# A change to a kernel

A Trainium2 kernel in raw Bass. Each change is traced through the code before it is run; then its result is given, and at the end why.

## The inputs

The reference program's inputs, by name, type and shape:

~~~text
x: float32 [4, 128, 128]
ctx_1024: float32 [4, 2048, 128]
mask_BxS2_if0: int32 [4, 2048]
mask_1x1xSxS2_ik0: int32 [1, 1, 128, 2048]
L0_xattn_Wk: float32 [128, 128]
L0_xattn_bk: float32 [128]
L0_xattn_Wv: float32 [128, 128]
L0_xattn_bv: float32 [128]
L0_xattn_Wq: float32 [128, 128]
L0_xattn_bq: float32 [128]
L0_xattn_Woff: float32 [80, 128]
L0_xattn_boff: float32 [80]
L0_xattn_Wo: float32 [128, 128]
L0_xattn_bo: float32 [128]
L0_attn_Wq: float32 [128, 128]
L0_attn_Wk: float32 [128, 128]
L0_attn_Wv: float32 [128, 128]
L0_attn_Wo: float32 [128, 128]
L0_attn_gn_weight: float32 [128]
L0_attn_gn_bias: float32 [128]
L0_ffn_Wg: float32 [8, 128]
L0_ffn_W1: float32 [8, 512, 128]
L0_ffn_b1: float32 [8, 512]
L0_ffn_Wo: float32 [128, 256]
L0_ffn_bo: float32 [128]
L1_xattn_Wq: float32 [128, 128]
L1_xattn_bq: float32 [128]
L1_xattn_Wk: float32 [128, 128]
L1_xattn_bk: float32 [128]
L1_xattn_Wv: float32 [128, 128]
L1_xattn_bv: float32 [128]
L1_xattn_Wo: float32 [128, 128]
L1_xattn_bo: float32 [128]
L1_attn_attention_mask: bool [2, 256]
L1_attn_ln1_w: float32 [128]
L1_attn_ln1_b: float32 [128]
L1_attn_ln2_w: float32 [128]
L1_attn_ln2_b: float32 [128]
L1_attn_conv_w: float32 [128, 2]
L1_attn_Wq: float32 [128, 64]
L1_attn_Wk: float32 [128, 64]
L1_attn_Wv: float32 [128, 128]
L1_attn_Wg: float32 [128, 128]
L1_attn_Wout: float32 [128, 128]
L1_attn_router_w: float32 [16, 8, 2]
L1_attn_w1: float32 [128, 352]
L1_attn_w3: float32 [128, 352]
L1_attn_w2: float32 [352, 128]
L1_ffn_router_w: float32 [8, 128]
L1_ffn_w1: float32 [8, 128, 512]
L1_ffn_w2: float32 [8, 512, 128]
~~~

## The kernel

This version passes the check below. Parts that the changes do not touch are left out, as marked.

~~~python
from contextlib import ExitStack
import concourse.bass as bass
import numpy as np
from concourse import mybir
F32 = mybir.dt.float32
BF16 = mybir.dt.bfloat16
I32 = mybir.dt.int32
ALU = mybir.AluOpType
ACT = mybir.ActivationFunctionType
AX = mybir.AxisListType
P = 128
B = 4
D = 128
S2 = 2048
H = 16
HD = D // H
NK = 5
E1 = H * NK
QL = 32
NE = 8
# ... lines 21 to 28 left out
TOK = B * P
UNITS = 8
STEPS = UNITS * NK
LEAD = 17
REACH = 31.4
WARM = 13
# ... lines 35 to 38 left out
def constants():
# ... lines 40 to 47 left out
    spot = np.ones((P, P), np.float32)
# ... lines 49 to 52 left out
    fit = np.stack([np.where(rr < 60, np.float32(S2) / np.float32(S2 - 1), 1.0), -1.0 * (term >= 1), -1.0 * (term >= 2)], 1)
# ... lines 54 to 57 left out
    mid = np.where(rr[:, None] < 60, 64 * hf[:, None] + jq // QL * QL + 14.96, odd)
# ... lines 59 to 86 left out
    c["c_rows"] = np.concatenate([t.reshape(-1), tri.reshape(-1)]).astype(np.float32)[None]
# ... lines 88 to 98 stand in the diff
COLS = {n: i for i, n in enumerate(
    ["bq", "gn_w", "gn_b", "x_bq", "x_bk", "eps", "ln1_w", "ln1_b", "conv0", "conv1", "ln2_w", "ln2_b"])}
B1COL = len(COLS)
NCOLS = B1COL + NE * 4
def layouts(i):
    f = lambda n: np.asarray(i[n])
    a = {}
# ... lines 106 to 111 stand in the diff
    wv = f("L0_xattn_Wv").T.reshape(D, H, 1, HD)
    wkv = np.concatenate([wk, wv], 2).reshape(D, 2 * D)
# ... lines 114 to 129 left out
    a["w_f1"] = f("L1_ffn_w1").transpose(1, 0, 2).reshape(D, NE * HID1)
# ... lines 131 to 137 stand in the diff
            f("L1_attn_ln2_w"), f("L1_attn_ln2_b")]
    a["cols"] = np.concatenate([np.stack(cols, 1), f("L0_ffn_b1").reshape(NE * 4, P).T], 1)
    a.update(constants())
    return {k: np.ascontiguousarray(v) for k, v in a.items()}
STAGES = "ABCDEF"
def program(nc, t, out):
    ctx = ExitStack()
    with ctx:
        def sb(name, shape, dt=F32):
            return ctx.enter_context(nc.sbuf_tensor(name, shape, dt))
        def sem(name):
            return ctx.enter_context(nc.semaphore(name))
# ... lines 150 to 156 left out
        pos = sb("pos_sb", [P, S2 // P])
        head16 = sb("head16_sb", [P, H])
# ... lines 159 to 165 stand in the diff
        RSTD = sb("RSTD", [P, B])
# ... lines 167 to 172 stand in the diff
        row = lambda n: rows[:, ROWS[n]]
        col = lambda n: cols[:, COLS[n]:COLS[n] + 1]
        w_a = sb("w_a_sb", [P, 3 * 256])
        wq, woff = w_a[:, 0:D], w_a[:, D:384].rearrange("p (g n) -> p g n", g=4)
        wkv, wo = w_a[:, 384:640], w_a[:, 640:768]
        w_b = sb("w_b_sb", [P, 6 * D])
        w_c = sb("w_c_sb", [P, 8 + 2 * D])
        w_d = sb("w_d_sb", [P, 4 * D])
# ... lines 181 to 193 left out
        SCR = sb("SCR", [P, 5120])
        before_b = room(SCR, 5120)
        KVW = sb("KVW", [P, 2 * B, H, 2, 2 * HD])
# ... lines 197 to 199 left out
        refc, fit, rest1, rest2 = place[:, 0:4], place[:, 4:5], place[:, 5:6], place[:, 6:7]
        loc, mid, pick = place[:, 7:71], place[:, 71:135], place[:, 135:155]
        QpT = before_b([P, TOK])
        Qq = before_b([P, 2, H, 2, HD])
# ... lines 204 to 212 stand in the diff
        SEL = SELH[:, 0:20 * P].rearrange("p (e m) -> p e m", e=20)
        spot = SELH[:, 20 * P:21 * P]
# ... lines 215 to 219 left out
        WIN = first([P, B, 160])
        TAIL = first([P, B, P])
        DEV = first([P, 4, 256])
# ... lines 223 to 249 left out
        after = room(KEEP, 5120)
        w_c1 = later([P, NE * 2 * HID0])
        after_c = room(w_c1, 4096)
        after_a = room(SCR, 5120)
# ... lines 254 to 258 left out
        SCOF = sb("SCO", [P, B * H * NK])[:, :]
        SCO = SCOF.rearrange("p (a g n k) -> p a g n k", a=2, g=4, n=8)
        GSCO = SCOF.rearrange("p (b h k) -> p b h k", b=B, h=H)
        VSF = keep([P, B * H * NK * HD])
        VS = VSF.rearrange("p (a g n d k) -> p a g n d k", a=2, g=4, n=8, d=HD)
# ... lines 264 to 266 left out
        CT = sb("CT", [P, B, D])
        CTA = CT[:, :, :].rearrange("p (a f) n -> p a f n", a=2)
        CTT = sb("CTT", [P, TOK])
# ... lines 270 to 277 left out
        qT = after([P, B, P])
# ... lines 279 to 289 left out
        PR = sb("PR", [P, B, NE])
# ... lines 291 to 306 left out
        MN = sb("MN", [P, B, H])
# ... lines 308 to 313 stand in the diff
        MIX = sb("MIX", [P, 4])
        QK = after_a([P, B, 2, 64])
# ... lines 316 to 318 left out
        GS = after_c([P, B, D])
        LGT = sb("LGT", [P, 2, B, H])
# ... lines 321 to 327 stand in the diff
        OQ = after_c([P, B, D])
        HF = room(decay[:, :, :].rearrange("p h t -> p (h t)"), 2048)([P, 3, TOK])
        BK = ctx.enter_context(nc.psum_tensor("BK", [P, 8, 512], F32))
        bank = lambda i: BK[:, i, :]
        loads = {n: sem("in_" + n) for n in (
            "x", "ident", "rows", "crows", "cols", "w_q", "w_a", "win", "tail", "pos", "sel", "w_b", "w_c",
            "w_c1", "w_d", "w_e", "w_f1", "w_f2", "decay", "flags")}
        dve_chain = sem("dve_chain")
        act_chain = sem("act_chain")
        pool_chain = sem("pool_chain")
        ln_var, ln_rstd, ln_xhat = sem("ln_var"), sem("ln_rstd"), sem("ln_xhat")
        ln_xT_ps, ln_xT = sem("ln_xT_ps"), sem("ln_xT")
# ... lines 340 to 346 stand in the diff
        a_z, a_exp, a_dev, a_sco, a_soft, a_mix, a_ctx = (sem("a_" + n) for n in ("z", "exp", "dev", "sco", "soft", "mix", "ctx"))
        ctx_ready, ctxT_ps, ctxT_ready, proj_ps = (sem(n) for n in ("ctx_ready", "ctxT_ps", "ctxT_ready", "proj_ps"))
        xb_ready, x_ready = sem("xb_ready"), sem("x_ready")
        b_qk_ps, b_v_ps, b_rot, b_v = (sem("b_" + n) for n in ("qk_ps", "v_ps", "rot", "v"))
# ... lines 351 to 355 left out
        d_mb, d_q_ps, d_q, d_blk, d_s_ps, d_mx, d_mn, d_exp = (
            sem("d_" + n) for n in ("mb", "q_ps", "q", "blk", "s_ps", "mx", "mn", "exp"))
        d_pT_ps, d_pT, d_pT2, d_o_ps, d_om = (sem("d_" + n) for n in ("pT_ps", "pT", "pT2", "o_ps", "om"))
# ... lines 359 to 362 left out
        flag_rows, flag_sum, flag_a, flag_d = (sem("flag_" + n) for n in ("rows", "sum", "a", "d"))
# ... lines 364 to 366 left out
        ga_ge, ga_d_ps, ga_abs, ga_w, ga_samp, ga_add, ga_exp, ga_ctx = (
            sem("ga_" + n) for n in ("ge", "d_ps", "abs", "w", "samp", "add", "exp", "ctx"))
        ga_zero = sem("ga_zero")
        gd_in, gd_mask, gd_m0, gd_kv_ps, gd_k, gd_v = (sem("gd_" + n) for n in ("in", "mask", "m0", "kv_ps", "k", "v"))
        gd_q, gd_s_ps, gd_chain, gd_neg, gd_exp, gd_tr, gd_p, gd_o_ps, gd_o, gd_oT_ps, gd_oT = (
# ... lines 372 to 380 stand in the diff
            done = len([q for q in before if (q in "CF") == (before[-1] in "CF")])
            if before[-1] in "CF":
                eng.wait_ge(e_sum, 2 * NE * done - 1 + half)
            else:
                eng.wait_ge(x_ready, 2 * done - 1 + half)
# ... lines 386 to 396 left out
        def vcopy(act, v):
            act.wait_ge(a_prod, v + 1)
            act.activation(VS[:, v // 4, v % 4].rearrange("p n d k -> p n d k"),
# ... lines 400 to 406 stand in the diff
        hbank = lambda u: bank(HBANKS[u % 6])
# ... lines 408 to 410 left out
        def _(sp):
# ... lines 412 to 424 stand in the diff
            load(head16[:, :], t["c_head16"], "flags")
            load(mtail[:, :], t["mask_q"][:, S2 - P:S2], "flags")
# ... lines 427 to 458 left out
        def _(pool):
            chain = [0]
            def settle(ins):
# ... lines 462 to 469 stand in the diff
            def power(n):
                for h in range(2):
# ... lines 472 to 507 stand in the diff
                    power(LN_C if s == "C" else LN_F)
                if s == "D":
                    pool.wait_ge(b_o_ps, 4)
                    pool.wait_ge(kd_ready, 1)
                    for b in range(B):
                        pool.tensor_tensor(QB[:, 0, 4 * b:4 * b + 4, :], kTd[:, b, :].unsqueeze(1).to_broadcast([P, 4, P]),
                                           head[:, :].unsqueeze(2).to_broadcast([P, 4, P]), ALU.mult).then_inc(d_blk, 1)
# ... lines 515 to 517 left out
                    pool.memset(own(ONEH[:, :, :]), 1.0).then_inc(d_blk, 1)
# ... lines 519 to 530 stand in the diff
                    q2 = Q2[:, :, :, :].rearrange("p b a n -> p (b a n)")
# ... lines 532 to 541 left out
        def _(act):
            chain = [0]
            def settle(ins):
                chain[0] += 1
                ins.then_inc(act_chain, 1)
                act.wait_ge(act_chain, chain[0])
# ... lines 548 to 584 stand in the diff
                        if v >= 4:
                            act.wait_ge(a_tr_ps, v - 3)
                        act.activation(SK[:, v % 4, :, 64 * i:64 * i + 64].rearrange("p k (j q) -> p j k q", j=2),
                                       bank(sample_bank(n))[:, 0:2 * NK * QL].rearrange("p (j k q) -> p j k q", j=2, k=NK),
                                       ACT.Copy).then_inc(a_sk, 1)
                    def exponentials(w):
# ... lines 591 to 597 stand in the diff
                        if v >= 2 and k == 0:
# ... lines 599 to 606 stand in the diff
# ... lines 607 to 614 left out
                    with act.If(flagged(act, flag_a, FAI)):
                        with act.Fori(0, B * (S2 // P) * E1) as n:
                            act.wait_ge(ga_d_ps, n + 2)
# ... lines 618 to 624 stand in the diff
                    act.activation(wv_mid[:, :], BK[:, 4, 0:D], ACT.Copy).then_inc(b_v, 1)
                    tail()
                    norm_T(LN_B, 7)
                    act.wait_ge(b_v_ps, 2)
                    act.activation(own(VZ), bank(4).rearrange("p (i j d) -> p i j d", i=16, j=4), ACT.Copy).then_inc(b_v, 1)
# ... lines 630 to 678 left out
                    def turned(b):
                        for g in (0, 2):
                            n = 4 * b + g
                            act.wait_ge(d_pT_ps, n + 1)
                            if b >= 2 and g == 0:
                                act.wait_ge(d_o_ps, b - 1)
                            act.activation(PT[:, b % 2, 4 * g:4 * g + 4, :], bank(4), ACT.Copy).then_inc(d_pT, 1)
# ... lines 686 to 731 left out
        def _(dve):
            chain = [0]
            def settle(ins):
                chain[0] += 1
                ins.then_inc(dve_chain, 1)
                dve.wait_ge(dve_chain, chain[0])
# ... lines 738 to 774 left out
            def mixing_weights():
# ... lines 776 to 778 left out
# ... lines 779 to 795 stand in the diff
                shape[axis] = n
                return v.to_broadcast(shape)
            dve.memset(KVW[0:64, :, :, 1, :], 0.0)
            dve.wait_ge(loads["x"], 16)
# ... lines 800 to 805 left out
            def tail():
                dve.wait_ge(loads["flags"], 80)
# ... lines 808 to 811 left out
# ... lines 812 to 818 stand in the diff
                dve.wait_ge(flag_sum, 2)
                dve.tensor_copy(FDI[:, :], BK[0:1, 0, 0:1]).then_inc(flag_d, 1)
            for s in STAGES:
                if s == "A":
# ... lines 823 to 829 left out
                    def split(g):
                        settle(dve.tensor_scalar(YW, Y[:, g, :], 0.0, -1.0, ALU.is_lt, ALU.mult))
                        settle(dve.scalar_tensor_tensor(out=IX, in0=Y[:, g, :], scalar=fit, in1=YW, op0=ALU.mult, op1=ALU.add))
                        settle(dve.tensor_copy(HI, IX))
                        settle(dve.scalar_tensor_tensor(out=REM, in0=HI, scalar=rest1, in1=IX, op0=ALU.mult, op1=ALU.add))
                        settle(dve.tensor_copy(MD, REM))
                        dve.scalar_tensor_tensor(out=R[:, g, :], in0=MD, scalar=rest2, in1=REM, op0=ALU.mult, op1=ALU.add)\
                           .then_inc(a_r, 1)
                    settle(positions(0))
# ... lines 839 to 855 stand in the diff
                        dve.wait_ge(loads["flags"], 64)
                        settle(dve.tensor_reduce(FLA[:, 0:1], MKB[:, :, :], AX.XY, ALU.max, apply_absolute_value=True))
# ... lines 858 to 870 stand in the diff
                    def soften(w, step):
                        a, g = w // 2, 2 * (w % 2)
                        z = SCO[:, a, g:g + 2].rearrange("p g n k -> p (g n) k")
                        m1, m2 = (v[:, :, :].rearrange("p b h -> p (b h)")[:, 16 * w:16 * w + 16] for v in (SM1, SM2))
                        if step == 0:
                            dve.wait_ge(a_sco, 2 * w + 2)
                            dve.tensor_reduce(m1, z, AX.X, ALU.min).then_inc(a_soft, 1)
                        if step == 1:
                            dve.wait_ge(a_soft, 4 * w + 1)
                            dve.tensor_tensor(z, z, over(m1, NK, 2), ALU.subtract).then_inc(a_z, 1)
                        if step == 2:
                            dve.wait_ge(a_exp, w + 1)
                            dve.tensor_reduce(m1, z, AX.X, ALU.add).then_inc(a_soft, 1)
                        if step == 3:
                            dve.wait_ge(a_soft, 4 * w + 2)
                            dve.reciprocal(m2, m1).then_inc(a_soft, 1)
                        if step == 4:
# ... lines 888 to 899 stand in the diff
                                    ins = dve.tensor_reduce(CTA[:, a, f, 32 * i:32 * i + 32].rearrange("p (h d) -> p h d", h=4),
                                                            VS[:, a, i].rearrange("p (h f) d k -> p f h d k", f=2)[:, f],
                                                            AX.X, ALU.add)
# ... lines 903 to 920 stand in the diff
                            score(v - 2)
                        if v >= 3 and v % 2 and k in (1, 2):
                            soften((v - 3) // 2, k - 1)
                        if v >= 4 and v % 2 == 0 and k < 3:
# ... lines 925 to 936 stand in the diff
# ... lines 937 to 972 left out
                                dve.tensor_tensor(GKV, BK[:, 7, 0:2 * D], row("bkv"), ALU.add).then_inc(ga_kv, 1)
# ... lines 974 to 1017 left out
                        for a in range(2):
                            ins = dve.tensor_copy(GU[:, 256 * a:256 * a + 256].rearrange("p (f c n) -> p f c n", f=2, c=2),
                                                  bank(6)[:, 256 * a:256 * a + 256].rearrange("p (c f n) -> p f c n", f=2, c=2))
# ... lines 1021 to 1028 stand in the diff
                    norm(LN_B, X, XH)
                    dve.wait_ge(loads["decay"], 64)
# ... lines 1031 to 1058 left out
                if s in "CF":
# ... lines 1060 to 1071 left out
                    other, own = over(PR[:, :, :], NE, 2), over(PR[:, :, :], NE, 3)
# ... lines 1073 to 1079 stand in the diff
                    settle(dve.tensor_reduce(RK[:, :, :], CMP[:, :, :, :], AX.X, ALU.add))
# ... lines 1081 to 1091 left out
                            ins = dve.scalar_tensor_tensor(out=X[:, b, :], in0=row("ff_bo"), scalar=S1[:, b:b + 1],
                                                           in1=X[:, b, :], op0=ALU.mult, op1=ALU.add)
# ... lines 1094 to 1124 left out
                if s == "D":
# ... lines 1126 to 1140 left out
                    def turned(b, g):
                        dve.wait_ge(d_pT_ps, 4 * b + g + 1)
                        if b >= 2 and g == 1:
                            dve.wait_ge(d_o_ps, b - 1)
                        dve.tensor_copy(PT[:, b % 2, 4 * g:4 * g + 4, :], bank(5).rearrange("p (h t) -> p h t", h=4)).then_inc(d_pT2, 1)
# ... lines 1146 to 1167 left out
                    with dve.If(flagged(dve, flag_d, FDI)):
# ... lines 1169 to 1176 left out
                        with dve.Fori(0, B) as b:
# ... lines 1178 to 1199 left out
                                                  None, ALU.mult).then_inc(gd_o, 1)
# ... lines 1201 to 1208 stand in the diff
                    dve.wait_ge(ln_xT_ps, xT_count(LN_E))
# ... lines 1210 to 1289 left out
        def _(pe):
# ... lines 1291 to 1299 left out
            def stay_warm(bk, n=WARM):
                for _ in range(n):
                    pe.matmul(BK[:, bk, 0:P], ident[:, :], ident[:, :], start=True, stop=True)
            def project(w, banks=(7, 5)):
                for b in range(B):
# ... lines 1305 to 1312 stand in the diff
                                   ident[:, :])
            ins.then_inc(ln_xT_ps, 1)
            def tail():
                pe.wait_ge(loads["w_d"], 16)
# ... lines 1317 to 1322 left out
            for s in STAGES:
                if s == "A":
                    def half_of(v, a, f):
# ... lines 1326 to 1354 stand in the diff
                        a, g = v // 4, v % 4
# ... lines 1356 to 1362 stand in the diff
                        ins.then_inc(a_ix_ps, 1)
# ... lines 1364 to 1380 left out
                    def back(v):
                        pe.wait_ge(a_sk, 2 * v + 2)
                        if v:
                            pe.wait_ge(a_vs, v)
                            pe.wait_ge(a_prod, v)
                        else:
                            pe.wait_ge(a_qq, 1)
                            pe.wait_ge(kvw_ready, 4)
# ... lines 1389 to 1394 stand in the diff
                    pe.wait_ge(a_sel, 1)
# ... lines 1396 to 1417 stand in the diff
                        pe.wait_ge(ga_once, 1)
                        pe.matmul(BK[:, 0, 0:B], ones[:, :], GSM[:, 3, :], start=True, stop=True).then_inc(ga_once_ps, 1)
# ... lines 1420 to 1445 left out
                        for i in range(4):
# ... lines 1447 to 1455 stand in the diff
                    pe.wait_ge(proj_ps, 2)
# ... lines 1457 to 1551 left out
                if s == "D":
# ... lines 1553 to 1604 left out
                    with pe.If(flagged(pe, flag_d, FDI)):
# ... lines 1606 to 1608 left out
                        with pe.Fori(0, B) as b:
# ... lines 1610 to 1637 left out
# ... lines 1638 to 1645 stand in the diff
                    pe.wait_ge(ln_xT, xT_count(LN_E))
                    pe.wait_ge(loads["w_e"], 64)
                    pe.wait_ge(l_mix, 1)
                    for b in range(B):
                        ins = pe.matmul(BK[:, b, 0:WE_O], XT[:, b * P:(b + 1) * P], w_e[:, 0:WE_O], start=True, stop=True)
# ... lines 1651 to 1657 stand in the diff
                    pe.wait_ge(ln_xT, xT_count(LN_E2))
                    for j, (o, w) in enumerate(FFT):
                        for c in range(2):
                            bk = j if c == 0 else (3, 4, 6)[j]
# ... lines 1662 to 1682 left out
~~~

## The check

Each version is built for the chip and then run in the instruction-level simulator with its race detector on. The run must end, and the outputs must be finite and agree with the reference within bounds. A version can fail by a data race, a semaphore race, a deadlock, NaN or inf, wrong values, a read of memory that it has not written, or a refusal by the build. The simulator fills memory that was never written with NaN and refuses most reads of bytes that still belong to an earlier tile. The race detector takes semaphore waits and drains, with what follows from them, as order. Queue order serves between TensorE's matmuls and transposes, except in the row-tile case below; on another engine it does not order a compute instruction's write after an earlier compute instruction's read, whatever the distance. It also counts as data races, when nothing orders them, two engines on one PSUM bank and 32-partition quadrant, reads included; two matmuls from different row tiles of one tiling mode into one bank and quadrant; and two Pool instructions in which different Q7 cores both read or both write the same 16 partitions, the cores being counted from each operand's start partition. A wait on an engine's compute instruction covers its earlier compute instructions. Most reads of SBUF or PSUM bytes last written under another tensor's name are refused, padding included.

## Change 1, to the kernel above

~~~diff
--- before.py
+++ after.py
@@ -88,11 +88,11 @@
     return c
 ROWS = {}
 _at = 0
-for _n, _w in (("bkv", 256), ("bq", D), ("bo", D), ("ff_bo", D), ("x_bv", D), ("x_bo", D), ("rw", 2 * D)):
+for _n, _w in (("bkv", 256), ("bq", D), ("bo", D), ("x_bo", D), ("ff_bo", D), ("x_bv", D), ("rw", 2 * D)):
     ROWS[_n] = slice(_at, _at + _w)
     _at += _w
 NROWS = _at
-EARLY = ROWS["bo"].stop
+EARLY = ROWS["x_bo"].stop
 ROPE1 = slice(0, 1024)
 BEFORE = slice(1024, 1088)
 WE_R, WE_G, WE_O, WE_FF = 256, 288, 416, 544
@@ -106,6 +106,8 @@
     a["x"] = f("x").transpose(1, 0, 2)
     ctxT = f("ctx_1024").transpose(2, 0, 1)
     a["ctxT"] = ctxT
+    a["win"] = np.concatenate([ctxT[:, :, S2 - LEAD:], ctxT[:, :, 0:160 - LEAD]], 2)
+    a["tail"] = ctxT[:, :, S2 - P:]
     a["mask_b"] = f("mask_BxS2_if0").astype(np.int32)
     a["mask_q"] = f("mask_1x1xSxS2_ik0")[0, 0].astype(np.int32)
     wk = f("L0_xattn_Wk").T.reshape(D, H, 1, HD)
@@ -131,7 +133,7 @@
     a["w_f2"] = f("L1_ffn_w2").reshape(NE, 4, P, D).transpose(2, 0, 1, 3).reshape(P, NE * 4 * D)
     bkv = np.concatenate([f("L0_xattn_bk").reshape(H, 1, HD), f("L0_xattn_bv").reshape(H, 1, HD)], 1)
     cw = f("L1_attn_conv_w").T
-    a["rows"] = np.concatenate([bkv.reshape(-1), f("L0_xattn_bq"), f("L0_xattn_bo"), f("L0_ffn_bo"), f("L1_xattn_bv"), f("L1_xattn_bo"),
+    a["rows"] = np.concatenate([bkv.reshape(-1), f("L0_xattn_bq"), f("L0_xattn_bo"), f("L1_xattn_bo"), f("L0_ffn_bo"), f("L1_xattn_bv"),
                                 f("L1_attn_router_w").transpose(2, 0, 1).reshape(-1)])[None]
     cols = [f("L0_xattn_bq"), f("L0_attn_gn_weight"), f("L0_attn_gn_bias"), f("L1_xattn_bq"), f("L1_xattn_bk"),
             np.full(D, EPS, np.float32), f("L1_attn_ln1_w"), f("L1_attn_ln1_b"), cw[0], cw[1],
@@ -159,7 +161,6 @@
         X = sb("X", [P, B, D])
         XH = sb("XH", [P, B, D])
         XT = sb("XT", [P, TOK])
-        XB = sb("XB", [P, B, D])
         STAT = sb("STAT", [P, B, 6])
         MV = sb("MV", [P, B, 2])
         VE = sb("VE", [P, B])
@@ -167,6 +168,7 @@
         MHALF = sb("MHALF", [P, B])
         ident = sb("ident", [P, P])
         rows = sb("rows_sb", [P, NROWS])
+        bias_row = sb("bias_row", [1, EARLY])
         crows = sb("crows_sb", [P, 1088])
         cols = sb("cols_sb", [P, NCOLS])
         head = sb("head_sb", [P, 4])
@@ -204,9 +206,8 @@
         Y = before_b([P, 4, 256])
         by_b = lambda v: v.rearrange("p (b n) -> p b n", b=B)
         YW, IX, REM = before_b([P, 256]), before_b([P, 256]), before_b([P, 256])
-        YW2, IX2, REM2 = before_b([P, 256]), before_b([P, 256]), before_b([P, 256])
-        BFS = before_b([P, 512]).bitcast(BF16)
-        HI, MD, HI2, MD2 = (BFS[:, 256 * i:256 * i + 256] for i in range(4))
+        BFS = before_b([P, 256]).bitcast(BF16)
+        HI, MD = BFS[:, 0:256], BFS[:, 256:512]
         R = sb("R", [P, 4, 256], BF16)
         SELR = sb("SELR", [P, 2048])
         SELH = SELR[:, :].bitcast(BF16)
@@ -308,6 +309,7 @@
         ones = sb("ones", [P, P])
         VMD = after([P, 16, P])
         XN = after_c([P, B, D])
+        XB = after_c([P, B, D])
         HT = after_c([P, TOK])
         VEX = sb("VEX", [P, B])
         RSTDX = sb("RSTDX", [P, B])
@@ -321,7 +323,7 @@
         LGE = sb("LGE", [P, 2, B, H])
         PDT = after_a([P, 10, 64])
         NS = after_a([P, B, H])
-        OH = sb("OH", [P, B, H])
+        OH = after_a([P, B, H])
         SMM = after_a([P, 10, H])
         DT = after_a([P, 10, H])
         OO = after_c([P, B, D])
@@ -340,7 +342,7 @@
         consts_ready = sem("consts_ready")
         kvw_ps, kvw_ready = sem("kvw_ps"), sem("kvw_ready")
         kd_ps, kd_ready, vd_ready = sem("kd_ps"), sem("kd_ready"), sem("vd_ready")
-        a_q_ps, a_qT, a_qq, a_off_ps, a_y, a_r, a_r2 = (sem("a_" + n) for n in ("q_ps", "qT", "qq", "off_ps", "y", "r", "r2"))
+        a_q_ps, a_qT, a_qq, a_off_ps, a_y, a_r = (sem("a_" + n) for n in ("q_ps", "qT", "qq", "off_ps", "y", "r"))
         a_sel = sem("a_sel")
         a_ix_ps, a_abs, a_w = sem("a_ix_ps"), sem("a_abs"), sem("a_w")
         a_samp_ps, a_sk, a_tr_ps, a_prod, a_vs = (sem("a_" + n) for n in ("samp_ps", "sk", "tr_ps", "prod", "vs"))
@@ -372,9 +374,8 @@
             sem("gd_" + n) for n in ("q", "s_ps", "chain", "neg", "exp", "tr", "p", "o_ps", "o", "oT_ps", "oT"))
         stored = sem("stored")
         PROJ = "ABDE"
-        BIASED = "ADE"
+        BIASED = "E"
         FFNS = "CF"
-        CTXT = "AE"
         nx = {s: i for i, s in enumerate(STAGES)}
         def stages_done(eng, n, half=1):
             before = STAGES[:n]
@@ -400,7 +401,7 @@
                            transposed_unit()[:, :, :, HD:2 * HD].rearrange("p k n d -> p n d k"), ACT.Copy).then_inc(a_vs, 1)
         sbank = lambda t: bank((0, 1, 2, 7)[t % 4])
         off_at = lambda g: bank((5, 6, 6, 4)[g])[:, g // 2 % 2 * 256:g // 2 % 2 * 256 + 256]
-        WBANKS = (3, 6, 4, 5)
+        WBANKS = (3, 7, 4, 5)
         def halves_of(bk0, bk1):
             return [BK[:, bk, 256 * h:256 * h + 256].rearrange("p (b n) -> p b n", b=2) for h, bk in enumerate((bk0, bk1))]
         HBANKS = (0, 1, 2, 3, 6, 7)
@@ -412,13 +413,12 @@
             def load(dst, src, s):
                 sp.dma_start(dst, src).then_inc(loads[s], 16)
             load(X[:, :, :], t["x"], "x")
-            load(WIN[:, :, 0:LEAD], t["ctxT"][:, :, S2 - LEAD:S2], "win")
-            load(WIN[:, :, LEAD:160], t["ctxT"][:, :, 0:160 - LEAD], "win")
             load(w_a[:, 0:384], t["w_a"][:, 0:384], "w_q")
             load(place[:, :], t["c_place"], "pos")
+            load(WIN[:, :, :], t["win"], "win")
             load(boff[:, :], t["boff"], "pos")
             load(w_d[:, :], t["w_d"], "w_d")
-            load(TAIL[:, :, :], t["ctxT"][:, :, S2 - P:S2], "tail")
+            load(TAIL[:, :, :], t["tail"], "tail")
             load(rows[:, EARLY:], t["rows"][:, EARLY:].to_broadcast([P, NROWS - EARLY]), "crows")
             load(MKB[:, :, :], t["mask_b"].rearrange("b (p j) -> p b j", p=P), "flags")
             load(pos[:, :], t["c_pos"], "flags")
@@ -462,8 +462,8 @@
                 chain[0] += 1
                 ins.then_inc(pool_chain, 1)
                 pool.wait_ge(pool_chain, chain[0])
+            pool.memset(ones[:, :], 1.0).then_inc(consts_ready, 1)
             pool.memset(MHALF[:, :], -0.5).then_inc(consts_ready, 1)
-            pool.memset(ones[:, :], 1.0).then_inc(consts_ready, 1)
             pool.wait_ge(consts_ready, 2)
             pool.memset(KVW[64:128, :, :, 0, :], 0.0).then_inc(consts_ready, 1)
             pool.wait_ge(consts_ready, 3)
@@ -472,36 +472,8 @@
                     pool.wait_ge(ln_var, 2 * n + 1 + h)
                     pair = slice(2 * h, 2 * h + 2)
                     pool.tensor_tensor(RSTD[:, pair], VE[:, pair], MHALF[:, pair], ALU.pow).then_inc(ln_rstd, 1)
-            def with_bias(n, name):
-                stages_done(pool, n) if n else pool.wait_ge(loads["x"], 16)
-                pool.wait_ge(loads["rows"], 16) if name == "bo" else pool.wait_ge(loads["crows"], 32)
-                pool.tensor_tensor(XB[:, :, :], X[:, :, :], row(name).unsqueeze(1).to_broadcast([P, B, D]),
-                                   ALU.add).then_inc(xb_ready, 1)
             power(LN_A)
             for s in STAGES:
-                if s == "A":
-                    for g in (1, 3):
-                        pool.wait_ge(a_y, g)
-                        settle(pool.tensor_scalar(YW2, Y[:, g, :], 0.0, -1.0, ALU.is_lt, ALU.mult))
-                        settle(pool.tensor_scalar(IX2, Y[:, g, :], fit, None, ALU.mult))
-                        settle(pool.tensor_tensor(IX2, IX2, YW2, ALU.add))
-                        settle(pool.tensor_copy(HI2, IX2))
-                        settle(pool.tensor_scalar(REM2, HI2, rest1, None, ALU.mult))
-                        settle(pool.tensor_tensor(REM2, REM2, IX2, ALU.add))
-                        settle(pool.tensor_copy(MD2, REM2))
-                        settle(pool.tensor_scalar(IX2, MD2, rest2, None, ALU.mult))
-                        pool.tensor_tensor(R[:, g, :], IX2, REM2, ALU.add).then_inc(a_r2, 1)
-                    pool.tensor_tensor(DEV.rearrange("p g (b n) -> p (g b) n", b=B), Y.rearrange("p g (b n) -> p (g b) n", b=B),
-                                       mid.unsqueeze(1).to_broadcast([P, 4 * B, 64]), ALU.subtract).then_inc(a_dev, 1)
-                    with_bias(nx[s], "bo")
-                    for w in range(2):
-                        a, g = w // 2, 2 * (w % 2)
-                        pool.wait_ge(a_soft, 4 * w + 4)
-                        pool.wait_ge(a_vs, 2 * w + 2)
-                        for i in (g, g + 1):
-                            v = VS[:, a, i]
-                            ins = pool.tensor_tensor(v, v, SCO[:, a, i].unsqueeze(2).to_broadcast([P, 8, HD, NK]), ALU.mult)
-                        ins.then_inc(a_mix, 1)
                 if s == "B":
                     power(LN_B)
                 if s in "CF":
@@ -519,12 +491,11 @@
                     pool.tensor_copy(own(VMD), vd[:, :, :].rearrange("p b (g j d) -> p (b g) j d", g=4, j=4))\
                         .then_inc(d_blk, 1)
                     power(LN_D)
-                    with_bias(nx[s], "x_bo")
                 if s == "E":
                     power(LN_E)
                     pool.wait_ge(l_vex, 1)
                     pool.tensor_tensor(RSTDX[:, :], VEX[:, :], MHALF[:, :], ALU.pow).then_inc(l_rstdx, 1)
-                    pool.wait_ge(loads["crows"], 32)
+                    pool.wait_ge(loads["crows"], 48)
                     pool.wait_ge(l_qkv, 3)
                     cs = crows[:, ROPE1].rearrange("p (a n) -> p a n", a=2)
                     qk = QK[:, :, :, :].rearrange("p b a n -> p (b a n)")
@@ -548,37 +519,45 @@
             def load(dst, src, s):
                 act.dma_start(dst, src).then_inc(loads[s], 16)
             load(ident[:, :], t["c_ident"], "ident")
+            load(bias_row[:, :], t["rows"][:, 0:EARLY], "rows")
             load(w_a[:, 384:768], t["w_a"][:, 384:768], "w_a")
+            load(spot, t["c_sel"].bitcast(BF16), "sel")
             load(cols[:, :], t["cols"], "cols")
-            load(spot, t["c_sel"].bitcast(BF16), "sel")
-            load(rows[:, 0:EARLY], t["rows"][:, 0:EARLY].to_broadcast([P, EARLY]), "rows")
+            load(rows[:, 0:EARLY], t["rows"][:, 0:EARLY].to_broadcast([P, EARLY]), "crows")
             def norm_T(n, bk):
                 act.wait_ge(ln_xT_ps, xT_count(n))
                 act.activation(XT[:, :], bank(bk), ACT.Copy).then_inc(ln_xT, 1)
             def ctx_T(s, bk):
-                k = CTXT.index(s)
-                act.wait_ge(ctxT_ps, k + 1)
-                act.activation(CTT[:, :], bank(bk), ACT.Copy, scale=-0.5 if s == "A" else 1.0).then_inc(ctxT_ready, 1)
+                if s == "A":
+                    for h in range(2):
+                        act.wait_ge(ctxT_ps, h + 1)
+                        act.activation(CTT[:, 256 * h:256 * h + 256], BK[:, bk[h], 256 * h:256 * h + 256], ACT.Copy, scale=-0.5)\
+                           .then_inc(ctxT_ready, 1)
+                else:
+                    act.wait_ge(ctxT_ps, 3)
+                    act.activation(CTT[:, :], bank(bk), ACT.Copy).then_inc(ctxT_ready, 1)
             def tail():
                 act.wait_ge(kd_ps, 1)
                 act.activation(kTd[:, :, :], bank(3), ACT.Identity, bias=col("x_bk")).then_inc(kd_ready, 1)
+            def kv_windows(b):
+                act.wait_ge(kvw_ps, b + 1)
+                for f in range(2):
+                    half = slice(64 * f, 64 * f + 64)
+                    ins = act.activation(KVW[half, 2 * b:2 * b + 2, :, f, :],
+                                         bank(WBANKS[b])[half].rearrange("p (j h n) -> p j h n", j=2, h=H), ACT.Copy)
+                ins.then_inc(kvw_ready, 1)
             for s in STAGES:
                 if s == "A":
                     norm_T(LN_A, 0)
                     act.wait_ge(loads["cols"], 16)
                     act.wait_ge(a_q_ps, 1)
                     act.activation(QpT[:, :], bank(1), ACT.Identity, bias=col("bq")).then_inc(a_qT, 1)
+                    kv_windows(0)
+                    kv_windows(1)
                     load(rope0[:, :, :], t["c_rope0"], "decay")
                     load(group[:, :], t["c_group"], "decay")
                     load(decay[:, :, :], t["c_decay"], "decay")
                     load(crows[:, :], t["c_rows"].to_broadcast([P, 1088]), "crows")
-                    def kv_windows(b):
-                        act.wait_ge(kvw_ps, b + 1)
-                        for f in range(2):
-                            half = slice(64 * f, 64 * f + 64)
-                            ins = act.activation(KVW[half, 2 * b:2 * b + 2, :, f, :],
-                                                 bank(WBANKS[b])[half].rearrange("p (j h n) -> p j h n", j=2, h=H), ACT.Copy)
-                        ins.then_inc(kvw_ready, 1)
                     def evac(v, i):
                         n = 2 * v + i
                         act.wait_ge(a_samp_ps, n + 1)
@@ -591,7 +570,6 @@
                         act.wait_ge(a_z, w + 1)
                         z = SCO[:, w // 2, 2 * (w % 2):2 * (w % 2) + 2].rearrange("p g n k -> p (g n k)")
                         act.activation(z, z, ACT.Exp, scale=float(-0.5 / np.sqrt(HD))).then_inc(a_exp, 1)
-                    kv_windows(0)
                     for u in range(STEPS):
                         v, k = u // NK, u % NK
                         act.wait_ge(a_ix_ps, u + 1)
@@ -599,8 +577,8 @@
                             act.wait_ge(a_samp_ps, 2 * (v - 1))
                         act.activation(WT[:, v % 2, :, :, k, :], sbank(u).rearrange("p (h u q) -> p h u q", h=4, u=4), ACT.Abs)\
                            .then_inc(a_abs, 1)
-                        if u in (1, 2, 3):
-                            kv_windows(u)
+                        if u in (1, 3):
+                            kv_windows(2 + u // 2)
                         if v >= 1 and k in (2, 3):
                             evac(v - 1, k - 2)
                         if v >= 2 and k == 0:
@@ -618,7 +596,7 @@
                             act.activation(GW, BK[:, 0, 0:P], ACT.Abs, bias=GPOS).then_inc(ga_abs, 1)
                         act.wait_ge(ga_once, 2)
                         act.activation(SCOF, SCOF, ACT.Exp).then_inc(ga_exp, 1)
-                    ctx_T("A", 6)
+                    ctx_T("A", (3, 4))
                 if s == "B":
                     settle(act.activation(VZ, ident[:, :].unsqueeze(1).to_broadcast([P, 16, P]), ACT.Copy, scale=0.0))
                     act.wait_ge(b_v_ps, 1)
@@ -779,17 +757,17 @@
                 settle(dve.tensor_scalar(MIX[:, 2:4], wb, c0, None, ALU.mult))
                 dve.tensor_tensor(MIX[:, 3:4], MIX[:, 3:4], MIX[:, 1:2], ALU.add)
                 dve.wait_ge(loads["w_e"], 64)
-                dve.wait_ge(loads["crows"], 32)
+                dve.wait_ge(loads["crows"], 48)
                 rw = rows[:, ROWS["rw"]].rearrange("p (r n) -> p r n", r=2)
                 settle(dve.tensor_tensor(HF[:, 0:2, 0:D], over(w_e[:, D:2 * D], 2), rw, ALU.mult))
                 dve.tensor_reduce(w_e[:, WE_R:WE_G].rearrange("p (r h) -> p r h", r=2),
                                   HF[:, 0:2, 0:D].rearrange("p r (h d) -> p r h d", h=H), AX.X, ALU.add).then_inc(l_mix, 1)
                 dve.wait_ge(l_mix, 1)
-            def residual(s, other):
+            def residual(s, other, banks=(7, 5)):
                 for h in range(2):
                     pair = slice(2 * h, 2 * h + 2)
                     dve.wait_ge(proj_ps, 2 * PROJ.index(s) + 1 + h)
-                    dve.tensor_tensor(X[:, pair, :], halves_of(7, 5)[h], other[:, pair, :], ALU.add).then_inc(x_ready, 1)
+                    dve.tensor_tensor(X[:, pair, :], halves_of(*banks)[h], other[:, pair, :], ALU.add).then_inc(x_ready, 1)
             def over(ap, n, axis=1):
                 v = ap.unsqueeze(axis)
                 shape = list(v.shape)
@@ -812,7 +790,7 @@
                 dve.tensor_tensor(FLD[:, 0:1], GNA[:, 0:1], GNA[:, 1:2], ALU.max).then_inc(flag_rows, 1)
             def tail_values():
                 dve.wait_ge(kd_ps, 2)
-                dve.wait_ge(loads["crows"], 32)
+                dve.wait_ge(loads["crows"], 48)
                 dve.tensor_tensor(vd[:, :, :], bank(6).rearrange("p (b n) -> p b n", b=B), over(row("x_bv"), B),
                                   ALU.add).then_inc(vd_ready, 1)
             def tail_flag():
@@ -839,17 +817,18 @@
                     split(0)
                     for g in (1, 2, 3):
                         positions(g).then_inc(a_y, 1)
-                    dve.wait_ge(a_y, 2)
+                    dve.wait_ge(a_y, 3)
+                    split(1)
                     def queries():
-                        dve.wait_ge(loads["rows"], 16)
                         dve.wait_ge(a_q_ps, 2)
                         for a in range(2):
-                            ins = dve.tensor_tensor(
+                            ins = dve.tensor_copy(
                                 Qq[:, a].rearrange("p h f d -> p f h d"),
-                                bank(6)[:, 256 * a:256 * a + 256].rearrange("p (f h d) -> p f h d", f=2, h=H),
-                                over(row("bq").rearrange("p (h d) -> p h d", h=H), 2), ALU.add)
+                                bank(6)[:, 256 * a:256 * a + 256].rearrange("p (f h d) -> p f h d", f=2, h=H))
                         ins.then_inc(a_qq, 1)
                     def reach():
+                        dve.tensor_tensor(DEV.rearrange("p g (b n) -> p (g b) n", b=B), Y.rearrange("p g (b n) -> p (g b) n", b=B),
+                                          over(mid, 4 * B), ALU.subtract).then_inc(a_dev, 1)
                         dve.wait_ge(a_dev, 1)
                         settle(dve.tensor_reduce(VM[:, :], DEV, AX.XY, ALU.max, apply_absolute_value=True))
                     def uncovered():
@@ -858,13 +837,15 @@
                         settle(dve.tensor_scalar(FLA[:, 0:1], FLA[:, 0:1], 0.0, None, ALU.not_equal))
                         settle(dve.tensor_scalar(GNA[:, 0:1], VM[:, :], REACH, None, ALU.is_gt))
                         dve.tensor_tensor(FLA[:, 0:1], FLA[:, 0:1], GNA[:, 0:1], ALU.max).then_inc(flag_rows, 1)
-                    def score(v):
+                    def products(v):
                         dve.wait_ge(a_tr_ps, v + 1)
                         src = transposed_unit()[:, :, :, 0:HD]
                         G = v % 4
                         qv = Qq[:, v // 4, 4 * G:4 * G + 4].rearrange("p h f d -> p (h f) d")
                         dve.wait_ge(a_sco, v) if v else dve.wait_ge(a_qq, 1)
                         dve.tensor_tensor(PRD[:, :, :, :], src, over(qv, NK), ALU.mult).then_inc(a_prod, 1)
+                    def score(v):
+                        G = v % 4
                         dve.wait_ge(a_prod, v + 1)
                         dve.tensor_reduce(SCO[:, v // 4, G], PRD[:, :, :, :].rearrange("p k n d -> p n k d"),
                                           AX.X, ALU.add).then_inc(a_sco, 1)
@@ -888,12 +869,11 @@
                             dve.wait_ge(a_soft, 4 * w + 3)
                             dve.tensor_tensor(z, z, over(m2, NK, 2), ALU.mult).then_inc(a_soft, 1)
                         if step == 5:
-                            if w >= 2:
-                                dve.wait_ge(a_soft, 4 * w + 4)
-                                dve.wait_ge(a_vs, 2 * w + 2)
-                                for i in (g, g + 1):
-                                    ins = dve.tensor_tensor(VS[:, a, i], VS[:, a, i], over(SCO[:, a, i], HD, 2), ALU.mult)
-                                ins.then_inc(a_mix, 1)
+                            dve.wait_ge(a_soft, 4 * w + 4)
+                            dve.wait_ge(a_vs, 2 * w + 2)
+                            for i in (g, g + 1):
+                                ins = dve.tensor_tensor(VS[:, a, i], VS[:, a, i], over(SCO[:, a, i], HD, 2), ALU.mult)
+                            ins.then_inc(a_mix, 1)
                             dve.wait_ge(a_mix, w + 1)
                             for i in (g, g + 1):
                                 for f in range(2):
@@ -903,18 +883,22 @@
                             ins.then_inc(a_ctx, 1)
                     for u in range(STEPS):
                         v, k = u // NK, u % NK
+                        if v >= 2 and k == 0:
+                            products(v - 2)
                         dve.wait_ge(a_abs, u + 1)
                         w = WT[:, v % 2, :, :, k, :]
                         dve.tensor_scalar(w, w, 1.0, -1.0, ALU.min, ALU.add).then_inc(a_w, 1)
-                        if u == 2:
+                        if u == 3:
                             split(2)
                         if u == 5:
                             queries()
+                        if u == 8:
+                            split(3)
                         if u == 18:
                             reach()
                         if u == 23:
                             uncovered()
-                        if u == 35:
+                        if u == 36:
                             dve.wait_ge(flag_sum, 1)
                             dve.tensor_copy(FAI[:, :], BK[0:1, 6, 256:257]).then_inc(flag_a, 1)
                         if v >= 2 and k == 0:
@@ -925,12 +909,15 @@
                             soften((v - 4) // 2, 2 + k)
                         if v >= 5 and v % 2 and k == 3:
                             soften((v - 5) // 2, 5)
+                    products(6)
                     score(6)
-                    for step in range(2, 6):
+                    for step in range(2, 5):
                         soften(2, step)
+                    products(7)
                     score(7)
                     soften(3, 0)
                     soften(3, 1)
+                    soften(2, 5)
                     for step in range(2, 6):
                         soften(3, step)
                     with dve.If(flagged(dve, flag_a, FAI)):
@@ -1021,8 +1008,7 @@
                         ins.then_inc(ga_ctx, 1)
                         dve.wait_ge(ga_once_ps, 4)
                         dve.tensor_copy(CT[:, :, :], by_b(bank(4))).then_inc(ga_ctx, 1)
-                    dve.wait_ge(xb_ready, 1)
-                    residual("A", XB)
+                    residual("A", X)
                 if s == "B":
                     stats(LN_B, X, of_stage(s))
                     tail_values()
@@ -1073,7 +1059,7 @@
                     dve.tensor_tensor(CMP[:, :, :, :], other, own, ALU.is_gt)
                     settle(dve.tensor_tensor(CMQ[:, :, :, :], other, own, ALU.is_equal))
                     if not k:
-                        dve.wait_ge(loads["crows"], 32)
+                        dve.wait_ge(loads["crows"], 48)
                     before = crows[:, BEFORE].rearrange("p (e f) -> p e f", e=NE)
                     settle(dve.tensor_tensor(CMQ[:, :, :, :], CMQ[:, :, :, :], over(before, B), ALU.mult))
                     settle(dve.tensor_tensor(CMP[:, :, :, :], CMP[:, :, :, :], CMQ[:, :, :, :], ALU.add))
@@ -1201,8 +1187,7 @@
                             dve.wait_ge(gd_oT_ps, b + 1)
                             dve.tensor_copy(CTT[:, bass.ds(b * P, P)], BK[:, 1, 0:P]).then_inc(gd_oT, 1)
                         dve.wait_ge(gd_oT, 1 + B)
-                    dve.wait_ge(xb_ready, BIASED.index("D") + 1)
-                    residual("D", XB)
+                    residual("D", X, (0, 1))
                 if s == "E":
                     stats(LN_E, X, of_stage(s))
                     norm(LN_E, X, XH)
@@ -1305,8 +1290,16 @@
                     ins = pe.matmul(BK[:, banks[b // 2], b * P:(b + 1) * P], CTT[:, b * P:(b + 1) * P], w, start=True, stop=True)
                     if b % 2:
                         ins.then_inc(proj_ps, 1)
+            def add_row(dst, row1, n, stop=False):
+                pe.matmul(dst, ones[0:1, :], row1.unsqueeze(1).to_broadcast([1, n, D]), start=True, stop=stop)
+            def project_half(w, h, bk):
+                for b in (2 * h, 2 * h + 1):
+                    ins = pe.matmul(BK[:, bk, b * P:(b + 1) * P], CTT[:, b * P:(b + 1) * P], w, start=False, stop=(b % 2 == 1))
+                ins.then_inc(proj_ps, 1)
+            pe.wait_ge(consts_ready, 1)
+            for _ in range(17):
+                pe.matmul(BK[:, 2, 0:P], ones[:, :], ones[:, :], start=True, stop=True)
             pe.wait_ge(loads["ident"], 16)
-            stay_warm(2, 8)
             for b in range(B):
                 pe.wait_ge(ln_xhat, xhat_count(LN_A) - 3 + b)
                 ins = pe.transpose(bank(0).rearrange("p (a f c n) -> p a c f n", a=2, f=2, c=2)[:, b // 2, b % 2], XH[:, b, :],
@@ -1326,29 +1319,32 @@
                         return v.rearrange("p (a c f n) -> p a c f n", a=2, c=2, f=2)[:, a, :, f, :]
                     def kv_windows(b):
                         dst = bank(WBANKS[b])
-                        pe.matmul(dst.rearrange("p (j n) -> p j n", j=2), ident[:, 0:1].to_broadcast([P, P]),
-                                  row("bkv").unsqueeze(1).to_broadcast([P, 2, 2 * D]), start=True, stop=False)
+                        pe.matmul(dst.rearrange("p (j n) -> p j n", j=2), ones[0:1, :],
+                                  bias_row[:, ROWS["bkv"]].unsqueeze(1).to_broadcast([1, 2, 2 * D]), start=True, stop=False)
                         for j in range(2):
                             ins = pe.matmul(dst[:, 2 * D * j:2 * D * j + 2 * D], WIN[:, b, QL * j:QL * j + P],
                                             wkv, start=False, stop=(j == 1))
                         ins.then_inc(kvw_ps, 1)
+                    pe.wait_ge(loads["rows"], 16)
+                    pe.wait_ge(loads["w_a"], 16)
+                    pe.wait_ge(loads["win"], 16)
+                    kv_windows(0)
                     pe.wait_ge(loads["w_q"], 16)
                     pe.wait_ge(ln_xT, xT_count(LN_A))
                     pe.matmul(bank(1), wq, XT[:, :], start=True, stop=True).then_inc(a_q_ps, 1)
+                    kv_windows(1)
                     pe.wait_ge(a_qT, 1)
                     for g in range(4):
                         for f in range(2):
                             ins = pe.matmul(off_at(g)[64 * f:64 * f + 64], woff[:, g, :],
                                             QpT.rearrange("p (a f m) -> p a f m", a=2, f=2)[:, :, f, :], start=True, stop=True)
                         ins.then_inc(a_off_ps, 1)
-                    pe.wait_ge(loads["rows"], 16)
-                    pe.wait_ge(loads["w_a"], 16)
-                    pe.wait_ge(loads["win"], 32)
-                    kv_windows(0)
                     def queries():
-                        pe.wait_ge(kvw_ready, 2)
+                        pe.wait_ge(a_y, 2)
+                        pe.matmul(bank(6).rearrange("p (i n) -> p i n", i=4), ones[0:1, :],
+                                  bias_row[:, ROWS["bq"]].unsqueeze(1).to_broadcast([1, 4, D]), start=True, stop=False)
                         for i in range(4):
-                            ins = pe.matmul(BK[:, 6, i * P:(i + 1) * P], XT[:, i * P:(i + 1) * P], wq, start=True, stop=True)
+                            ins = pe.matmul(BK[:, 6, i * P:(i + 1) * P], XT[:, i * P:(i + 1) * P], wq, start=False, stop=(i == 3))
                         ins.then_inc(a_q_ps, 1)
                     def spread(u):
                         v, k = u // NK, u % NK
@@ -1356,7 +1352,9 @@
                         if u >= 4:
                             pe.wait_ge(a_abs, u - 3)
                         if k == 0 and a == 0:
-                            pe.wait_ge(a_r2 if g % 2 else a_r, g // 2 + 1)
+                            pe.wait_ge(a_r, g + 1)
+                        if u == 3:
+                            pe.wait_ge(kvw_ready, 2)
                         for h in range(4):
                             ins = pe.matmul(sbank(u)[:, h * P:(h + 1) * P], SEL[:, NK * h + k, :], R[:, g, a * P:(a + 1) * P],
                                             start=True, stop=True)
@@ -1389,6 +1387,8 @@
                         if v == 5:
                             pe.wait_ge(flag_rows, 1)
                             pe.matmul(BK[0:1, 6, 256:257], FLA[:, :], ones[:, 0:1], start=True, stop=True).then_inc(flag_sum, 1)
+                        if v == 6:
+                            pe.wait_ge(flag_a, 1)
                         for k in range(NK):
                             ins = pe.transpose(BK[:, 5 + k // 4, k % 4 * P:k % 4 * P + P], SK[:, v % 4, k, :], ident[:, :])
                         ins.then_inc(a_tr_ps, 1)
@@ -1396,22 +1396,23 @@
                     for u in range(STEPS):
                         v, k = u // NK, u % NK
                         spread(u)
-                        if u in (1, 2, 3):
-                            pe.wait_ge(a_y, (2, 3, 3)[u - 1])
-                            kv_windows(u)
+                        if v >= 2 and k == 0:
+                            back(v - 2)
+                        if u in (1, 3):
+                            pe.wait_ge(a_y, 3)
+                            kv_windows(2 + u // 2)
                         if u == 4:
                             queries()
                         if v >= 1 and k in (1, 2):
                             sample(v - 1, k - 1)
-                        if v >= 1 and k == 4:
-                            back(v - 1)
+                    back(6)
                     sample(7, 0)
                     sample(7, 1)
                     back(7)
-                    def turned():
-                        pe.wait_ge(a_ctx, 4)
-                        for i in range(4):
-                            ins = pe.transpose(half_of(bank(6), i // 2, i % 2), CT[:, i, :], ident[:, :])
+                    def turned(h):
+                        pe.wait_ge(a_ctx, 2 * h + 2)
+                        for i in (2 * h, 2 * h + 1):
+                            ins = pe.transpose(half_of(bank(3 + h), i // 2, i % 2), CT[:, i, :], ident[:, :])
                         ins.then_inc(ctxT_ps, 1)
                     with pe.If(flagged(pe, flag_a, FAI)):
                         pe.sem_inc(ga_kv_ps, 1)
@@ -1447,9 +1448,22 @@
                             ins = pe.transpose(BK[:, 4, i * P:(i + 1) * P], GU[:, i * P:(i + 1) * P], ident[:, :])
                         ins.then_inc(ga_once_ps, 1)
                         pe.wait_ge(ga_ctx, 3)
-                    turned()
+                    pe.wait_ge(a_abs, STEPS)
+                    add_row(halves_of(7, 5)[0], bias_row[:, ROWS["bo"]], 2)
+                    pe.wait_ge(a_sk, 16)
+                    turned(0)
+                    pe.wait_ge(a_vs, UNITS)
+                    pe.wait_ge(a_prod, UNITS)
+                    add_row(halves_of(7, 5)[1], bias_row[:, ROWS["bo"]], 2)
                     pe.wait_ge(ctxT_ready, 1)
-                    project(wo)
+                    project_half(wo, 0, 7)
+                    pe.wait_ge(a_soft, 15)
+                    stay_warm(2, 4)
+                    pe.wait_ge(a_mix, 4)
+                    stay_warm(2, 3)
+                    turned(1)
+                    pe.wait_ge(ctxT_ready, 2)
+                    project_half(wo, 1, 5)
                 if s == "B":
                     pe.wait_ge(loads["w_b"], 16)
                     pe.wait_ge(loads["decay"], 64)
@@ -1638,8 +1652,12 @@
                             pe.wait_ge(gd_o, 1 + b * H + H)
                             pe.transpose(BK[:, 1, 0:P], GO, ident[:, :]).then_inc(gd_oT_ps, 1)
                         pe.wait_ge(gd_oT, 1 + B)
-                    pe.wait_ge(d_om, 4)
-                    project(w_d[:, 3 * D:4 * D])
+                    pe.wait_ge(d_exp, 4 * B)
+                    for h in range(2):
+                        add_row(halves_of(0, 1)[h], bias_row[:, ROWS["x_bo"]], 2)
+                    for h in range(2):
+                        pe.wait_ge(d_om, 2 * h + 2)
+                        project_half(w_d[:, 3 * D:4 * D], h, h)
                 if s == "E":
                     stay_warm(3)
                     norm_T(LN_E, 7)
@@ -1651,7 +1669,7 @@
                     ins.then_inc(l_qkv_ps, 1)
                     pe.wait_ge(ctx_ready, 1)
                     transposes(CT, 7, ctxT_ps)
-                    pe.wait_ge(ctxT_ready, len([q for q in STAGES if q in "AE"]))
+                    pe.wait_ge(ctxT_ready, 3)
                     project(w_e[:, WE_O:WE_FF], (6, 7))
                     stay_warm(3)
                     norm_T(LN_E2, 5)
~~~

### Trace

1. The diff in order.
- Row order becomes bkv, bq, bo, x_bo, ff_bo, x_bv, rw. EARLY = 256+3·128 = 640.
- Host arrays `win` and `tail` are added, and `rows` is permuted.
- XB moves to `after_c`, OH to `after_a`. `bias_row` [1,640] is new, and the second split set is dropped.
- `a_r2` is dropped, BIASED becomes "E", and WBANKS becomes (3,7,4,5).
- SP loads WIN once. Pool sets `ones` first and loses its splits, DEV, `with_bias` and two mixes.
- ACT loads `bias_row` on "rows" and the broadcast rows on "crows". `ctx_T` goes by halves and `kv_windows` moves.
- DVE takes all splits, DEV and mixes. `score` is divided, and the crows waits become 48.
- PE adds biases with K=1 matmuls, moves `back`, and projects by halves in A (banks 7,5) and D (banks 0,1).

2. Rows. `a["rows"]` is concatenated in the order of ROWS. "crows" receives three DMAs (SP `EARLY:`, ACT `0:EARLY`, ACT crows), a total of 48, and every printed wait asks for 48. "rows" receives only `bias_row`, 16, and PE waits for 16. ff_bo and x_bv are read after crows 48.

3. Does anything read rows[:, 0:EARLY] without a wait? `queries` no longer reads bq. `dve.tensor_tensor(GKV, ..., row("bkv"), ...)` does, inside `If(flag_a)`. The earlier DVE wait on rows 16 is gone, and no printed crows wait comes before this read. The neighbouring lines are left out. This matters only if the flag is set, which needs a nonzero mask element or a deviation above REACH = 31.4, so it stays a conditional doubt.

4. WIN: `ctxT` is [D,B,S2], so the concatenation gives 17+143 = 160 columns, which matches. PE waits win 16 for one DMA. TAIL has the same shape as before.

5. Space: XB (2048 B) and OH (256 B) leave, `bias_row` (2560 B) enters, so the net is +256 B. `before_b` shrinks. The printed users of `after_c` (XN, XB, HT, GS, OO, OQ) are 512 words each, 3072 of 4096; some users are left out.

6. Warmup: PE waits consts_ready 1. Pool's first increment now belongs to `ones`. The MHALF increment follows on the same strict queue, so 1 implies `ones`. Bank 2 has no other user yet.

7. Window banks. kv(0) goes to bank 3, kv(1) to bank 7, both before any sample or spread. Spread u=3 uses `sbank(3)` = bank 7 and waits `kvw_ready, 2`, which ACT posts before its loop. kv(2) goes to bank 4 at u=1 after a_y 3, so positions(3) has left bank 4. kv(3) goes to bank 5 at u=3. ACT evacuates 2 and 3 at u=1 and u=3, in the same order. The bias matmul has start=True over all 512 columns, then the halves accumulate with start=False, so the bits are set as the Trainium skill's PSUM page requires.

8. Queries: PE waits a_y 2, so positions 1 and 2 have left bank 6. The bias covers 4·128 columns with start=True, then four matmuls accumulate. DVE copies after a_q_ps 2. back(0) waits a_qq 1. The K=1 operands are `ones[0:1]` and `bias_row`, both at partition 0; the 128-row matmuls are another tiling mode, so the different-row-tile rule does not name them.

9. Splits. v=0..3 need a_r 1..4 at u=0,5,10,15. DVE does split 0 and 1 before the loop, 2 at u=3, 3 at u=8. Does split(1) overwrite REM while split(0)'s last op reads it? The first `settle` of split(1) waits on a later DVE instruction, which covers it.

10. Pipeline at v=2, u=10: PE spread(10), then back(0) needs a_sk 2 from evac(0,1) at ACT u=8, which needs sample(0,1) at PE u=7. DVE products(0) waits a_tr_ps 1 before a_abs 11. ACT abs(10) needs spread(10) and `a_samp_ps` 2, which sample(0,1) at PE u=7 gives. No cycle forms. Middle, v=5: back(3) needs a_vs 3 and a_prod 3, both from earlier trips. evac(4) at u=27 needs a_tr_ps 1, long posted. PRD reuse: products(v) waits a_sco v.

11. Flag: back(5) at u=35 writes BK[0:1,6,256] then transposes into bank 6. DVE reads at u=36 after products(5) saw a_tr_ps 6, so PE has finished. Does ACT's vcopy(5) read bank 6 at the same time? Its guard `v >= 2 and k == 0` places it in trip 35 (the body is left out), before abs 36, and DVE waits a_abs 37, which covers it. back(6) waits flag_a 1 before touching bank 6.

12. Last trips: DVE runs products(6), score(6), soften(2,2..4) to a_soft 12, products(7), score(7), soften(3,0) to 13, soften(3,1), then soften(2,5), which needs a_soft 12 and a_vs 6. soften(3,2..4) reaches 16. PE's wait for 15 is met by step 3. All a_mix increments are now DVE, 1..4.

13. A's output. a_abs 40 frees bank 7 (u=39). `add_row` starts BK[:,7,0:256]. turned(0) uses bank 3 after a_sk 16. The second `add_row` starts BK[:,5,256:512] after a_vs 8 and a_prod 8. Halves accumulate at b·128: 0,128 in bank 7 and 256,384 in bank 5, matching `halves_of(7,5)`. ACT reads bank 3 columns 0:256, then bank 4 columns 256:512, matching `half_of`. a_ctx 2 means CT blocks 0,1 and a_ctx 4 means blocks 2,3. ctxT counts are 2 in A and 3 in E, and all printed waits agree.

14. DEV: DVE writes, waits a_dev 1, then reduces; `over(mid,16)` is [P,16,64]. Residual writes X in place; the `with_bias` Pool readers of X have gone, and the PSUM input is single.

15. D: `d_exp, 4*B` = 16 must be reachable, and banks 0,1 must be idle after it. Four head groups for each b fit 16; the increments and the output bank are left out. `d_om, 2` could be ambiguous if two engines post it, and those lines are left out. Columns 0:256 of bank 0 and 256:512 of bank 1 match `residual("D", X, (0,1))`. E writes banks 0..3 only after ln_xT, which follows the residual.

16. Weighing: no printed line gives a certain fault. Open are the conditional bkv read and the unseen D counts. The riskiest new access is the flag read in bank 6 at u=36, closed by a_abs 37, a_tr_ps 6 and PE's flag_a wait. The forecast is that it passes; a data race is the next most likely.

Verdict before the run: it passes the check (chance of passing: 76 in 100).

### Result

The version passed the check.

## Why change 1 passed

A near version failed with a data race:

~~~text
PsumBankConflict: PSUM bank conflict (core 0): PE WRITE(BK) and the earlier DVE READ(BK) both use PSUM bank 6, partitions 0-31, and nothing orders them: the earlier instruction is DVE instruction #123 and engine PE is only synchronized with DVE instructions through #115.
Prior Instruction I-1020 : DVE TensorCopy wait:S[flag_sum]>=1 out=[dt.int32@FAI_set:[[1, 1], [1, 1]]] in=[dt.float32@BK_set+3328:[[4096, 1], [1, 1]]]  update:S[flag_a]++1
[cut]
~~~

From that version to this one:

~~~diff
--- before.py
+++ after.py
@@ -899,5 +899,5 @@
                         if u == 23:
                             uncovered()
-                        if u == 38:
+                        if u == 36:
                             dve.wait_ge(flag_sum, 1)
                             dve.tensor_copy(FAI[:, :], BK[0:1, 6, 256:257]).then_inc(flag_a, 1)
@@ -1388,4 +1388,6 @@
                             pe.wait_ge(flag_rows, 1)
                             pe.matmul(BK[0:1, 6, 256:257], FLA[:, :], ones[:, 0:1], start=True, stop=True).then_inc(flag_sum, 1)
+                        if v == 6:
+                            pe.wait_ge(flag_a, 1)
                         for k in range(NK):
                             ins = pe.transpose(BK[:, 5 + k // 4, k % 4 * P:k % 4 * P + P], SK[:, v % 4, k, :], ident[:, :])
~~~

The riskiest place is the flag word in bank 6. `back(5)` writes `BK[0:1, 6, 256:257]`, DVE copies it to `FAI`, and `back(6)` then transposes k=4 into the same bank.

In the passing kernel the copy stood at `u == 35`, ahead of the multiply of `score(5)` that raises `a_prod` to 6. The `a_prod` 6 wait of `back(6)` therefore covered it.

The change runs `products(5)` at the head of trip 35 and the copy in trip 36, so `a_prod` 6 no longer covers the copy. `if v == 6: pe.wait_ge(flag_a, 1)` orders it instead.

The near version copied at `u == 38` and lacked that wait. Its message names PE WRITE(BK) on bank 6 against the DVE TensorCopy into `FAI_set`, with PE synchronized only through DVE #115 while the copy is #123. That #115 is the multiply of `products(5)`, and that the write is the bank 6 transpose of `back(6)`, is likely.

The rule, two engines on one bank and quadrant needing order, comes from the check and the message, and the PSUM page agrees. The wait cannot hang: the copy needs `flag_sum` 1 and `a_abs` 37, both served by PE work issued before `back(6)`.

On a chip. No chip run of this version is shown, and a pass in the simulator leaves that open.

The trace in hindsight. The forecast was right. Step 11 decided it: `a_tr_ps` 6 and `a_abs` 37 stand before the DVE copy, and PE waits `flag_a` 1 before `back(6)`. It did not say that the old cover, `a_prod` 6, had been lost. One clause of step 15 is false: E does not write banks 0..3 only after `ln_xT`, because its first line, `stay_warm(3)`, writes bank 3 before that wait. It does no harm here, since `residual("D", X, (0, 1))` reads only banks 0 and 1.

Steps 5, 11 and 15 rested partly on left-out lines: other users of `after_c`, the place of `vcopy(5)`, and the D-stage counts. The pass settles these for the path that ran. Step 3's read of `row("bkv")` under `If(flag_a)` with no printed crows wait stays open; nothing shown says that branch was executed, so it is not run.

To carry over. When a producer's semaphore increment is moved ahead of a PSUM read that used to precede it, recheck each later writer of that bank that relied on the increment, and find a wait that covers the read itself.
